# A change to a kernel

A Trainium2 kernel in raw Bass. Each change is traced through the code before it is run; then its result is given, and at the end why.

## The inputs

From the reference program:

~~~python
kernel_name = 'mk_recurrent_d1_jaxref_r4_983f5b'
_drawn_inputs = setup_inputs
def setup_inputs(seed: int=0):
    np.random.seed(seed)
    _w = jnp.asarray
    def _L0_attn_setup():
        import jax, jax.numpy as jnp
        import numpy as np
        N_HEADS = 16
        WINDOW = 128
        EPS = 1e-06
        NEG_INF = -1e+30
        def _l2norm(t):
            n = jnp.sqrt(jnp.sum(t * t, axis=-1, keepdims=True))
            return t / jnp.maximum(n, EPS)
        key = jax.random.key(seed)
        ks = jax.random.split(key, 5)
        B, T, D = (2, 512, 256)
        scale = 1.0 / np.sqrt(D)
        return {'x': jax.random.normal(ks[0], (B, T, D), dtype=jnp.float32), 'Wq': jax.random.normal(ks[1], (D, D), dtype=jnp.float32) * scale, 'Wk': jax.random.normal(ks[2], (D, D), dtype=jnp.float32) * scale, 'Wv': jax.random.normal(ks[3], (D, D), dtype=jnp.float32) * scale, 'Wo': jax.random.normal(ks[4], (D, D), dtype=jnp.float32) * scale}
    _L0_attn_in = _L0_attn_setup()
    def _L0_ffn_setup():
        import jax, jax.numpy as jnp
        import numpy as np
        BLOCK = 16
        _GRID = jnp.array([0.0, 0.5, 1.0, 1.5, 2.0, 3.0, 4.0, 6.0], dtype=jnp.float32)
        _MID = jnp.array([0.25, 0.75, 1.25, 1.75, 2.5, 3.5, 5.0], dtype=jnp.float32)
        def fp4_quant_dequant(x):
            shape = x.shape
            xb = x.reshape(shape[:-1] + (shape[-1] // BLOCK, BLOCK))
            scale = jnp.max(jnp.abs(xb), axis=-1, keepdims=True) / 6.0
            scale = jnp.maximum(scale, jnp.float32(1e-12))
            xn = xb / scale
            idx = jnp.searchsorted(_MID, jnp.abs(xn))
            q = _GRID[idx] * jnp.sign(xn) * scale
            return q.reshape(shape)
        def fp4_linear(x, w):
            xq = fp4_quant_dequant(x)
            wq = fp4_quant_dequant(w)
            return jnp.einsum('bsk,nk->bsn', xq, wq)
        key = jax.random.key(seed)
        k1, k2, k3, k4 = jax.random.split(key, 4)
        H, I = (256, 704)
        x = jax.random.normal(k1, (4, 1024, H), dtype=jnp.float32)
        w_gate = jax.random.normal(k2, (I, H), dtype=jnp.float32) * 0.02
        w_up = jax.random.normal(k3, (I, H), dtype=jnp.float32) * 0.02
        w_down = jax.random.normal(k4, (H, I), dtype=jnp.float32) * 0.02
        return {'x': x, 'w_gate': w_gate, 'w_up': w_up, 'w_down': w_down}
    _L0_ffn_in = _L0_ffn_setup()
    _d = {'L0_attn_x': _L0_attn_in['x'], 'L0_attn_Wq': _L0_attn_in['Wq'], 'L0_attn_Wk': _L0_attn_in['Wk'], 'L0_attn_Wv': _L0_attn_in['Wv'], 'L0_attn_Wo': _L0_attn_in['Wo'], 'L0_ffn_w_gate': _L0_ffn_in['w_gate'], 'L0_ffn_w_up': _L0_ffn_in['w_up'], 'L0_ffn_w_down': _L0_ffn_in['w_down']}
    _x0 = _d['L0_attn_x']
    _d['L0_attn_x'] = jax.random.normal(jax.random.fold_in(jax.random.key(seed), 1), (2, 2048, 256), dtype=_x0.dtype)
    del _x0
    return _d
def setup_inputs(seed=0):
    import zlib
    import numpy as np
    out = dict(_drawn_inputs(seed))
    spreads = {}
    factors = {'L0_attn_Wq': 8.0,
     'L0_attn_Wk': 8.0,
     'L0_attn_Wv': 8.0,
     'L0_attn_Wo': 8.0,
     'L0_ffn_w_gate': 8.0,
     'L0_ffn_w_up': 8.0,
     'L0_ffn_w_down': 8.0}
    for name, (base, spread) in spreads.items():
        noise = np.random.default_rng([zlib.crc32(name.encode()), seed]).standard_normal(out[name].shape)
        drawn = base * np.exp(spread * noise) if base else spread * noise
        out[name] = jnp.asarray(drawn.astype(out[name].dtype))
    for name, factor in factors.items():
        out[name] = (out[name] * factor).astype(out[name].dtype)
    return out
~~~

## The kernel

This version passes the check below. Parts that the changes do not touch are left out, as marked.

~~~python
import math
from contextlib import ExitStack
import numpy as np
import concourse.bass as bass
from concourse import mybir
F32, F32R, F16, I32 = mybir.dt.float32, mybir.dt.float32r, mybir.dt.float16, mybir.dt.int32
ALU = mybir.AluOpType
ACT = mybir.ActivationFunctionType
AX = mybir.AxisListType.X
P = 128
BATCH, SEQ, D = 2, 2048, 256
HEADS, HD = 16, 16
FF = 704
QB = 16
TILES = BATCH * SEQ // P
TPB = SEQ // P
KT = D // P
FT = math.ceil(FF / P)
FP = FT * P
HALF = FF // 2
GU_ROWS = 2 * FF // P
LN_EPS, NORM_EPS, SCALE_MIN = 1e-5, 1e-6, 1e-12
STEP_BITS = 0x40800000
MAGIC_A, MAGIC_B = 1.5 * 2**21, 1.5 * 2**22
TIE = 1.0 + 2.0**-22
RSQRT_SEED = 1597463007.0
BIAS_CENTRE = 80
X_GROUP = 4
X_RING = 16
# ... lines 30 to 35 stand in the diff
    with ctx:
        def sb(name, shape, dt=F32):
            return ctx.enter_context(nc.sbuf_tensor(name, shape, dt))
        def sem(name):
            return ctx.enter_context(nc.semaphore(name))
        x_all = sb("x_all", [P, X_RING, D])
        ident = sb("ident", [P, P])
        ident16 = sb("ident16", [P, P], F16)
        wproj = [sb(f"wproj_{p}", [P, KT, 4 * D], F32R) for p in ("hi", "lo")]
# ... lines 45 to 51 stand in the diff
        qk_stack = sb("qk_stack", [P, 2 * HEADS, 4, HD], F16)
        qk_sq = sb("qk_sq", [P, 2 * HEADS, HD])
        qk_raw = sb("qk_raw", [P, 2 * HEADS, HD])
        qk_unit = sb("qk_unit", [P, 2 * HEADS, HD])
        stats = sb("stats", [P, 6])
        moments = [sb(f"moments{i}", [P, 2]) for i in range(3)]
        NS = 2 * HEADS + 1
        ss = sb("ss", [P, NS])
        rsq = [sb(f"rsq{i}", [P, NS]) for i in range(2)]
        newton = sb("newton", [P, NS])
        rstd = sb("rstd", [P, 3])
        xn = [sb(f"xn{i}", [P, D]) for i in range(2)]
        xq = [sb(f"xq{i}", [P, D]) for i in range(2)]
        class Scratch:
            def __init__(self, tag, width):
                self.amax = sb(f"{tag}_amax", [P, width // QB])
                self.scale = sb(f"{tag}_scale", [P, width // QB])
                self.wide = sb(f"{tag}_wide", [P, width // QB])
                self.rscale = sb(f"{tag}_rscale", [P, width // QB])
                self.norm = sb(f"{tag}_norm", [P, width])
                self.magic = sb(f"{tag}_magic", [P, width])
        sx, sh = Scratch("sx", D), Scratch("sh", FF)
        xnT = [[sb(f"xnT{p}{i}", [P, KT, P], F32R) for p in ("hi", "lo")] for i in range(2)]
        xqT = [[sb(f"xqT{p}{i}", [P, KT, P], F32R) for p in ("hi", "lo")] for i in range(2)]
        gate = [sb(f"gate{i}", [P, HALF]) for i in range(2)]
        h_raw = [sb(f"h_raw{i}", [P, FF]) for i in range(2)]
        h_q = [sb(f"h_q{i}", [P, FP]) for i in range(2)]
        hT = [sb(f"hT_{p}", [P, FT, P], F32R) for p in ("hi", "lo")]
        ffn_gate = [sb(f"ffn_gate{i}", [P, D]) for i in range(FG_BUFS)]
        pv_t = sb("pv_t", [P, HEADS // 4, P])
        den = sb("den", [P, HEADS])
# ... lines 83 to 89 stand in the diff
        esem = {e: sem(f"s_{e}") for e in ENG}
        s_load = {n: sem(f"s_load_{n}") for n in
                  ["wproj", "wg", "wu", "wd", "keyfac", "ident", *[f"x{i}" for i in range(X_LOADS)]]}
        s_store = [sem(f"s_store{i}") for i in range(Y_BUFS)]
        at = {("load", n): (s, 16) for n, s in s_load.items()}
        steps = {e: [] for e in [*ENG, "sync"]}
        fresh = {e: [] for e in ENG}
        def step(eng, fn, waits=(), name=None):
            fresh[eng].append((fn, [w for w in waits if w is not None], name))
        held = {e: {} for e in ENG}
        def settle(order={}):
            for eng, queued in fresh.items():
                groups, group = {}, []
                for s in queued:
                    group.append(s)
                    if s[2] is not None:
                        groups[s[2][0]] = groups.get(s[2][0], []) + group
                        if eng not in order:
                            steps[eng] += group
                        group = []
                assert not group
                if eng in order:
                    for label in order[eng].split():
                        if label[0] == "<":
                            steps[eng] += held[eng].pop(label[1:], [])
                            held[eng][label[1:]] = groups.pop(label[1:], [])
                        else:
                            steps[eng] += groups.pop(label, [])
                    assert not groups, (eng, list(groups))
                queued.clear()
        def emit(eng, engine):
            for fn, waits, name in steps[eng]:
# ... lines 122 to 126 left out
        def v(fn, waits=(), name=None): step("dve", fn, waits, name)
        def a(fn, waits=(), name=None): step("act", fn, waits, name)
        def g(fn, waits=(), name=None): step("pool", fn, waits, name)
        def pe(fn, waits=(), name=None): step("pe", fn, waits, name)
        bank_reader = [None] * BANKS
        turn = [0]
        def take(last_reader):
            b = turn[0] % BANKS
            turn[0] += 1
            free, bank_reader[b] = bank_reader[b], last_reader
            return bank[b], free
        def blocks(ap):
            return ap.rearrange("p (n b) -> p n b", b=QB)
        def per_block(ap, n):
            return ap.rearrange("p (n o) -> p n o", o=1).to_broadcast([P, n, QB])
        def quantise(tag, t, src, dst, s, src_ready, dst_free, mul):
            width = src.shape[1]
            n = width // QB
            amax, scale, wide, rscale = (z[:, 0:n] for z in (s.amax, s.scale, s.wide, s.rscale))
            norm, magic = s.norm[:, 0:width], s.magic[:, 0:width]
            k = lambda w: (f"{w}.{tag}", t)
            v(lambda e: e.tensor_reduce(amax, blocks(src), AX, ALU.max, apply_absolute_value=True),
              [src_ready, s.free], k("amax"))
            v(lambda e: e.tensor_scalar(scale, amax, 1.0 / 6.0, SCALE_MIN, ALU.mult, ALU.max),
              [k("amax")], k("scale"))
            v(lambda e: e.tensor_scalar(wide, scale, TIE, None, ALU.mult), [k("scale")], k("wide"))
            v(lambda e: e.reciprocal(rscale, wide), [k("wide")], k("rscale"))
            step(mul, lambda e: e.tensor_tensor(blocks(norm), blocks(src), per_block(rscale, n), ALU.mult),
                 [k("rscale")], k("norm"))
            v(lambda e: e.tensor_scalar(magic.bitcast(I32), norm.bitcast(I32), STEP_BITS, None,
                                        ALU.bitwise_and), [k("norm")], k("bits"))
            a(lambda e: e.activation(magic, magic, ACT.Copy, bias=MAGIC_B, scale=MAGIC_A),
              [k("bits")], k("magic"))
            step(mul, lambda e: e.tensor_tensor(norm, norm, magic, ALU.add), [k("magic")], k("up"))
            step(mul, lambda e: e.tensor_tensor(norm, norm, magic, ALU.subtract), [k("up")], k("grid"))
            step(mul, lambda e: e.tensor_tensor(blocks(dst), blocks(norm), per_block(scale, n), ALU.mult),
                 [k("grid"), dst_free], k("q"))
            s.free = k("q")
        sx.free = sh.free = None
        def transpose_split(tag, t, srcs, hi, lo, src_ready, dst_free):
            cols = P * len(srcs)
            b, free = take((f"lo.{tag}", t))
            for j, s in enumerate(srcs):
                pe(lambda e, j=j, s=s: e.transpose(b[:, j * P:(j + 1) * P], s, ident[:]),
                   [*src_ready, ("load", "ident"), free] if j == 0 else (),
                   (f"tr.{tag}", t) if j == len(srcs) - 1 else None)
            a(lambda e: e.activation(hi, b[:, 0:cols], ACT.Copy), [(f"tr.{tag}", t), dst_free], (f"hi.{tag}", t))
            v(lambda e: e.tensor_tensor(lo, b[:, 0:cols], hi.bitcast(F32), ALU.subtract),
              [(f"hi.{tag}", t)], (f"lo.{tag}", t))
        def product(out, lhs, rhs, lo, hi, kts, waits, name, free):
            terms = [(0, 0), (0, 1), (1, 0)]
            n = 0
            for kt in range(kts):
                for i, j in terms:
                    first, last = n == 0, n == kts * 3 - 1
                    pe(lambda e, i=i, j=j, kt=kt, first=first, last=last:
                       e.matmul(out, lhs[i][:, kt, :], rhs[j][:, kt, lo:hi], start=first, stop=last),
                       [*waits, free] if first else (), name if last else None)
# ... lines 185 to 235 stand in the diff
        flat = lambda z: z[:].rearrange("p k n -> p (k n)")
        per_head = lambda z, n: z.rearrange("p (h o) -> p h o", o=1).to_broadcast([P, n, HD])
        def ln_stats(t):
            m = moments[t % 3]
            v(lambda e: e.bn_stats(stats[:], x_all[:, t % X_RING, :]),
              [("load", f"x{t // X_GROUP}"), since(t - 1, "moments")], ("stats", t))
            v(lambda e: e.bn_aggr(m[:], stats[:]), [("stats", t)], ("moments", t))
            v(lambda e: e.tensor_scalar(ss[:, 2 * HEADS:NS], m[:, 1:2], LN_EPS, None, ALU.add),
              [("moments", t)], ("var", t))
        def keep_rstd(t, r, ready):
            v(lambda e: e.tensor_copy(rstd[:, t % 3:t % 3 + 1], r), [ready], ("rstd", t))
        def x_norm(t):
            m = moments[t % 3]
            v(lambda e: e.tensor_scalar(xn[t % 2][:], x_all[:, t % X_RING, :], m[:, 0:1],
                                        rstd[:, t % 3:t % 3 + 1], ALU.subtract, ALU.mult),
              [("rstd", t), since(t - 2, "tr.xn")], ("xn", t))
            quantise("x", t, xn[t % 2][:], xq[t % 2][:], sx, ("xn", t), since(t - 2, "tr.xq"), "dve")
        def x_transposes(t):
            transpose_split("xn", t, [xn[t % 2][:, k * P:(k + 1) * P] for k in range(KT)],
                            *map(flat, xnT[t % 2]), [("xn", t)], since(t - 2, "v_mm"))
            transpose_split("xq", t, [xq[t % 2][:, k * P:(k + 1) * P] for k in range(KT)],
                            *map(flat, xqT[t % 2]), [("q.x", t)], since(t - 2, "up_mm1"))
        def projections(t):
# ... lines 259 to 265 stand in the diff
            a(lambda e: e.activation(qk_raw[:], qk, ACT.Copy), [since(t - 1, "unit")], ("qk_raw", t))
            v(lambda e: e.tensor_reduce(ss[:, 0:2 * HEADS], qk_sq[:], AX, ALU.add), [("qk_sq", t)], ("ss_raw", t))
            v(lambda e: e.tensor_scalar(ss[:, 0:2 * HEADS], ss[:, 0:2 * HEADS], NORM_EPS**2, None, ALU.max),
              [("ss_raw", t)], ("ss", t))
            more = t + 2 < TILES
            if more:
                ln_stats(t + 2)
            n = NS if more else 2 * HEADS
            r, done = rsqrt("rs", t, ss[:, 0:n], n, [("ss", t), since(t + 2, "var")])
            if more:
                keep_rstd(t + 2, r[:, 2 * HEADS:NS], done)
            unit = qk_unit[:]
            v(lambda e: e.tensor_tensor(unit, qk_raw[:], per_head(r[:, 0:2 * HEADS], 2 * HEADS), ALU.mult),
              [done, ("qk_raw", t), since(t - 1, "hi_k2")], ("unit", t))
            q_, k_ = slice(0, HEADS), slice(HEADS, 2 * HEADS)
            hi = qk_stack[:, :, 0, :]
            a(lambda e: e.activation(hi, unit, ACT.Copy), [("unit", t), since(t - 1, "kT_mm")], ("hi_qk", t))
            v(lambda e: e.tensor_tensor(qk_stack[:, q_, 2, :], unit[:, q_], hi[:, q_], ALU.subtract),
              [("hi_qk", t)], ("lo_q", t))
            v(lambda e: e.tensor_tensor(qk_stack[:, k_, 1, :], unit[:, k_], hi[:, k_], ALU.subtract),
              [("hi_qk", t)], ("lo_k", t))
# ... lines 287 to 296 stand in the diff
                    ("kT", HEADS, k_slots[:, t % K_SLOTS], [("lo_k", t), ("hi_k2", t)], since(t - K_SLOTS, "scores3"))):
                b, free = take((nm, t))
                b16 = b[:].bitcast(F16).rearrange("p (h n) -> p h n", n=P)
                for pr in range(HEADS // 2):
                    src = qk_stack[:, h0 + 2 * pr:h0 + 2 * pr + 2, :, :].rearrange("p h s d -> p (h s d)")
# ... lines 302 to 308 stand in the diff
            return (0 if own < prev else 1), slice(lo, hi + 1, hi - lo)
        def scores(j, grp):
            own, pair = halves(j)
            first = j % TPB == 0
            older = (f"exp{grp - 1}", j) if grp else since(j - 1, "exp3")
            for n in range(GRP):
                e_, b_ = divmod(n, 2)
                head = grp * GRP + n
                r = slice(64 * b_, 64 * b_ + 3 * HD)
                keys = k_slots[r, j % K_SLOTS, head // 2, :]
                if first:
                    out, qs = sc[:, b_, e_, own, :], q_slots[r, j % Q_SLOTS, head // 2, :]
                else:
                    out, qs = sc[:, b_, e_], q_slots[r, pair, head // 2, :]
                pe(lambda e, out=out, keys=keys, qs=qs: e.matmul(out, keys, qs, start=True, stop=True),
                   [("qT", j), ("kT", j), older] if n == 0 else (), (f"scores{grp}", j) if n == GRP - 1 else None)
            side = slice(own, own + 1) if first else slice(0, 2)
            src = sc[:, :, :, side, :].rearrange("p b e h q -> p (b e) h q")
            dst = probs[j % P_BUFS][:, grp, :, side, :]
            a(lambda e: e.activation(dst, src, ACT.Exp),
              [(f"scores{grp}", j), since(j - P_BUFS, "pv") or ("lo.wd4", 0)], (f"exp{grp}", j))
            own_p = probs[j % P_BUFS][:, grp, :, own, :]
            prev_p = probs[j % P_BUFS][:, grp, :, 1 - own, :]
            g(lambda e: e.affine_select(out=own_p, in_=own_p, compare_op=ALU.is_ge, fill=0.0, base=0,
                                        pattern=[[0, GRP], [-1, P]], channel_multiplier=1),
              [(f"exp{grp}", j)], (f"mask_own{grp}", j))
            if not first:
                g(lambda e: e.affine_select(out=prev_p, in_=prev_p, compare_op=ALU.is_gt, fill=0.0, base=0,
                                            pattern=[[0, GRP], [1, P]], channel_multiplier=-1),
                  [(f"exp{grp}", j)], (f"mask_prev{grp}", j))
        def attend(i):
            last = i % TPB == TPB - 1
            b, free = take(("pv_t", i))
            own = halves(i)[0]
            waits = [("v_own", i), ("mask_own3", i), free]
            if not last:
                nxt = 1 - halves(i + 1)[0]
                waits += [("v_next", i + 1), ("mask_prev3", i + 1)]
            for grp in range(4):
                for part in range(1 if last else 2):
                    for n in range(GRP):
                        e_, b_ = divmod(n, 2)
                        t = i + part
                        pr = probs[t % P_BUFS][:, grp, b_ * 2 + e_, own if part == 0 else nxt, :]
                        va = vals[:, t % V_SLOTS, part, grp * GRP + n, :]
                        done = grp == 3 and n == GRP - 1 and (part == 1 or last)
                        pe(lambda e, n=n, grp=grp, pr=pr, va=va, part=part: e.matmul(
                            b[32 * n:32 * n + 32, grp * P:(grp + 1) * P], va, pr,
                            start=part == 0, stop=part == 1 or last),
                           waits, ("pv", i) if done else None)
                        waits = ()
            a(lambda e: e.activation(pv_t[:].rearrange("p g q -> p (g q)"), b[:], ACT.Copy),
              [("pv", i), since(i - 1, "pv_back")], ("pv_t", i))
        def normalise(i):
            b, free = take(("att", i))
            for grp in range(4):
                pe(lambda e, grp=grp: e.transpose(b[:, grp * P:(grp + 1) * P], pv_t[:, grp, :], ident[:]),
                   [("pv_t", i), free] if grp == 0 else (), ("pv_back", i) if grp == 3 else None)
            o = b[:].rearrange("p (h c) -> p h c", c=32)
            v(lambda e: e.reciprocal(den[:], o[:, :, HD]), [("pv_back", i)], ("den", i))
            v(lambda e: e.tensor_tensor(att[:].rearrange("p (h d) -> p h d", d=HD), o[:, :, 0:HD],
                                        per_head(den[:], HEADS), ALU.mult),
              [("den", i), since(i - 1, "tr.att")], ("att", i))
        def att_transposes(i):
            transpose_split("att", i, [att[:, k * P:(k + 1) * P] for k in range(KT)],
                            *map(flat, attT), [("att", i)], since(i - 1, "wo_mm"))
        def output(i):
            bo, free = take(("gated", i))
            product(bo[:, 0:D], attT, wproj, 3 * D, 4 * D, KT, [("lo.att", i)], ("wo_mm", i), free)
            yb = y[i % Y_BUFS]
            v(lambda e: e.tensor_tensor(yb[:], bo[:, 0:D], ffn_gate[i % FG_BUFS][:], ALU.mult),
              [("wo_mm", i), ("ffn_gate", i), since(i - Y_BUFS, "store")], ("gated", i))
            g(lambda e: e.tensor_tensor(yb[:], yb[:], x_all[:, i % X_RING, :], ALU.add), [("gated", i)], ("y", i))
# ... lines 382 to 384 left out
            nxt = i // X_GROUP + X_RING // X_GROUP
            if i % X_GROUP == X_GROUP - 1 and nxt < X_LOADS:
                load(f"x{nxt}", *xg(nxt), [("y", i)])
        def gate_up(t, half):
            lo, hi = half * HALF, (half + 1) * HALF
            bg, free = take((f"silu{half}", t))
            product(bg[:, 0:HALF], xqT[t % 2], wgu, lo, hi, KT, [("lo.xq", t), ("lo.wgu18", 0)],
                    (f"gate_mm{half}", t), free)
            bu, free = take((f"h{half}", t))
            product(bu[:, 0:HALF], xqT[t % 2], wgu, FF + lo, FF + hi, KT, (), (f"up_mm{half}", t), free)
            a(lambda e: e.activation(gate[half][:], bg[:, 0:HALF], ACT.Silu),
              [(f"gate_mm{half}", t), since(t - 1, f"h{half}")], (f"silu{half}", t))
            v(lambda e: e.tensor_tensor(h_raw[t % 2][:, lo:hi], bu[:, 0:HALF], gate[half][:], ALU.mult),
              [(f"silu{half}", t), (f"up_mm{half}", t), since(t - 2, "norm.h")], (f"h{half}", t))
        def h_quantise(t):
            quantise("h", t, h_raw[t % 2][:], h_q[t % 2][:, 0:FF], sh, ("h1", t), since(t - 2, "tr.h1"), "pool")
        def h_transposes(t):
            for part, (k0, k1) in enumerate(((0, 4), (4, FT))):
                transpose_split(f"h{part}", t, [h_q[t % 2][:, k * P:(k + 1) * P] for k in range(k0, k1)],
                                *[z[:, k0:k1, :].rearrange("p k n -> p (k n)") for z in hT],
                                [("q.h", t), ("pad_h", t % 2)], since(t - 1, "down_mm"))
        def down(t):
            b, free = take(("down", t))
            product(b[:, 0:D], hT, wdn, 0, D, FT, [("lo.h1", t), ("lo.wd4", 0)], ("down_mm", t), free)
            fg = ffn_gate[t % FG_BUFS][:]
            a(lambda e: e.activation(fg, b[:, 0:D], ACT.Copy), [("down_mm", t), since(t - FG_BUFS, "gated")], ("down", t))
        def down_silu(t):
            fg = ffn_gate[t % FG_BUFS][:]
            a(lambda e: e.activation(fg, fg, ACT.Silu), [("down", t)], ("ffn_gate", t))
        for t in (0, 1):
            ln_stats(t)
# ... lines 416 to 479 stand in the diff
            if 0 <= t - 4:
                output(t - 4)
            if 0 <= t - 1 < TILES:
                scores(t - 1, 0)
            if t < TILES:
                gate_up(t, 0)
            if 0 <= t - 1 < TILES:
                h_transposes(t - 1)
            if t < TILES:
                gate_up(t, 1)
                h_quantise(t)
            if 0 <= t - 1 < TILES:
# ... lines 492 to 494 left out
            if t + 1 < TILES:
                x_transposes(t + 1)
            if t + 2 < TILES:
                x_norm(t + 2)
            if 0 <= t - 1 < TILES:
                down(t - 1)
                scores(t - 1, 2)
            if 0 <= t - 2 < TILES:
                down_silu(t - 2)
            if 0 <= t - 3 < TILES:
                normalise(t - 3)
            if t < TILES:
                stack_transposes(t)
            if 0 <= t - 1 < TILES:
                scores(t - 1, 3)
# ... lines 510 to 515 stand in the diff
        for eng in ENG:
            n = 0
            for _, _, name in steps[eng]:
                if name is not None:
                    n += 1
                    at[name] = (esem[eng], n)
        with nc.Block() as block:
            @block.tensor
            def _(e): emit("pe", e)
            @block.vector
            def _(e): emit("dve", e)
            @block.scalar
            def _(e): emit("act", e)
            @block.gpsimd
            def _(e): emit("pool", e)
            @block.sync
            def _(e):
                emit("sync", e)
                for i in range(Y_BUFS):
                    e.wait_ge(s_store[i], 16 * len(range(i, TILES, Y_BUFS)))
def kernel(L0_attn_x, L0_attn_Wq, L0_attn_Wk, L0_attn_Wv, L0_attn_Wo, L0_ffn_w_gate, L0_ffn_w_up, L0_ffn_w_down):
# ... lines 537 to 543 stand in the diff
            [np.asarray(w).T for w in (L0_attn_Wq, L0_attn_Wk, L0_attn_Wv, L0_attn_Wo)], axis=1)),
        "wg": np.ascontiguousarray(L0_ffn_w_gate),
        "wu": np.ascontiguousarray(L0_ffn_w_up),
        "wd": np.ascontiguousarray(L0_ffn_w_down),
        "key_factors": np.exp(-slopes * offset).astype(np.float32),
        "identity": np.eye(P, dtype=np.float32),
    }
    nc = bacc.Bacc("TRN2", target_bir_lowering=False, num_devices=1)
    aps = [nc.dram_tensor(n, v.shape, mybir.dt.from_np(v.dtype), kind="ExternalInput").ap() for n, v in arrays.items()]
    out = nc.dram_tensor("out", (BATCH * SEQ, D), F32, kind="ExternalOutput").ap()
    build(nc, *aps, out)
    r = run_bass_kernel_spmd(nc, [arrays], core_ids=[0])
    return r.results[0]["out"].reshape(BATCH, SEQ, D)
~~~

## The check

Each version is built for the chip and then run in the instruction-level simulator with its race detector on. The run must end, and the outputs must be finite and agree with the reference within bounds. A version can fail by a data race, a semaphore race, a deadlock, NaN or inf, wrong values, a read of memory that it has not written, or a refusal by the build. The simulator fills memory that was never written with NaN and refuses most reads of bytes that still belong to an earlier tile.

## Change 1, to the kernel above

~~~diff
--- before.py
+++ after.py
@@ -30,6 +30,7 @@
 P_BUFS, Q_SLOTS, K_SLOTS, V_SLOTS, Y_BUFS, FG_BUFS = 3, 4, 2, 4, 3, 4
 X_LOADS = TILES // X_GROUP
 GRP = 4
+GU_LOTS = [(0, 3, "dve"), (3, 5, "pool"), (5, 7, "dve"), (7, 9, "pool"), (9, GU_ROWS, "dve")]
 BANKS = 6
 def build(nc, x_d, wproj_d, wg_d, wu_d, wd_d, keyfac_d, ident_d, out_d):
     ctx = ExitStack()
@@ -45,7 +46,8 @@
         wgu = [sb(f"wgu_{p}", [P, KT, 2 * FF], F32R) for p in ("hi", "lo")]
         wdn = [sb(f"wdn_{p}", [P, FT, D], F32R) for p in ("hi", "lo")]
         keyfac = sb("keyfac", [P, 2, HEADS])
-        probs = [sb(f"probs{i}", [P, HEADS // GRP, GRP, 2, P]) for i in range(P_BUFS)]
+        probs_all = sb("probs", [P, P_BUFS, HEADS // GRP, GRP, 2, P])
+        probs = [probs_all[:, i] for i in range(P_BUFS)]
         q_slots = sb("q_slots", [P, Q_SLOTS, HEADS // 2, P], F16)
         k_slots = sb("k_slots", [P, K_SLOTS, HEADS // 2, P], F16)
         vals = sb("vals", [P, V_SLOTS, 2, HEADS, 32])
@@ -83,7 +85,7 @@
         att = sb("att", [P, D])
         attT = [sb(f"attT_{p}", [P, KT, P], F32R) for p in ("hi", "lo")]
         y = [sb(f"y{i}", [P, D]) for i in range(Y_BUFS)]
-        stage = [b[:].rearrange("p a b c d -> p (a b c d)") for b in probs]
+        stage = probs_all[:].rearrange("p i a b c d -> p (i a b c d)")
         sc = ctx.enter_context(nc.psum_tensor("scores", [P, 2, 2, 2, P], F32))
         bank = [ctx.enter_context(nc.psum_tensor(f"bank{i}", [P, 512], F32)) for i in range(BANKS)]
         ENG = {"pe": nc.tensor, "dve": nc.vector, "act": nc.scalar, "pool": nc.gpsimd}
@@ -185,51 +187,55 @@
                     n += 1
         def rsqrt(tag, t, src, n, ready):
             k = lambda w: (f"{w}.{tag}", t)
-            r0, r1, tmp = rsq[0][:, 0:n], rsq[1][:, 0:n], newton[:, 0:n]
-            v(lambda e: e.tensor_scalar(r0.bitcast(I32), src.bitcast(I32), -0.5, RSQRT_SEED,
+            y0, z, tmp = rsq[0][:, 0:n], rsq[1][:, 0:n], newton[:, 0:n]
+            c = 3.0 / 8.0
+            v(lambda e: e.tensor_scalar(y0.bitcast(I32), src.bitcast(I32), -0.5, RSQRT_SEED,
                                         ALU.mult, ALU.add), ready, k("seed"))
-            cur, other, prev = r0, r1, k("seed")
-            for i in range(3):
-                v(lambda e, c=cur: e.tensor_tensor(tmp, c, c, ALU.mult), [prev], k(f"sq{i}"))
-                v(lambda e: e.scalar_tensor_tensor(tmp, tmp, -0.5, src, ALU.mult, ALU.mult),
-                  [k(f"sq{i}")], k(f"hx{i}"))
-                v(lambda e, c=cur, o=other: e.scalar_tensor_tensor(o, tmp, 1.5, c, ALU.add, ALU.mult),
-                  [k(f"hx{i}")], k(f"it{i}"))
-                cur, other, prev = other, cur, k(f"it{i}")
-            return cur, prev
+            v(lambda e: e.tensor_tensor(tmp, y0, y0, ALU.mult), [k("seed")], k("rs1"))
+            v(lambda e: e.tensor_tensor(tmp, tmp, src, ALU.mult), [k("rs1")], k("rs2"))
+            v(lambda e: e.scalar_tensor_tensor(tmp, tmp, -10.0 / 3.0, tmp, ALU.add, ALU.mult), [k("rs2")], k("rs3"))
+            v(lambda e: e.scalar_tensor_tensor(z, tmp, 5.0, y0, ALU.add, ALU.mult), [k("rs3")], k("rs4"))
+            v(lambda e: e.tensor_tensor(tmp, z, z, ALU.mult), [k("rs4")], k("rs5"))
+            v(lambda e: e.scalar_tensor_tensor(tmp, tmp, -0.5 * c**3, src, ALU.mult, ALU.mult), [k("rs5")], k("rs6"))
+            v(lambda e: e.scalar_tensor_tensor(y0, tmp, 1.5 * c, z, ALU.add, ALU.mult), [k("rs6")], k("root"))
+            return y0, k("root")
         def sync(fn, waits=()):
             steps["sync"].append((fn, list(waits), None))
         def load(name, dst, src, waits=()):
             sync(lambda e: e.dma_start(dst, src).then_inc(s_load[name], 16), waits)
-        stage_raw = stage[0][:, 0:GU_ROWS * D]
-        stage_dn = stage[2][:, 0:2 * FF]
-        stage_proj = stage[2][:, 2 * FF:2 * FF + KT * 4 * D]
+        n_gu, n_dn, n_pr = GU_ROWS * D, 2 * FF, KT * 4 * D
+        cuts = np.cumsum([0, n_gu, n_gu, n_dn, n_dn, n_pr, 4 * n_gu // QB, 4 * n_dn // QB])
+        gu_raw, gu_magic, dn_raw, dn_magic, pr_raw, gu_small, dn_small = (
+            stage[:, c0:c1] for c0, c1 in zip(cuts, cuts[1:]))
         xg = lambda i: (x_all[:, i * X_GROUP % X_RING:i * X_GROUP % X_RING + X_GROUP, :],
                         x_d[i * X_GROUP * P:(i + 1) * X_GROUP * P, :].rearrange("(t p) d -> p t d", p=P))
         load("x0", *xg(0))
-        load("ident", ident[:], ident_d)
+        load("wproj", pr_raw.rearrange("p (k n) -> p k n", k=KT), wproj_d.rearrange("(k p) n -> p k n", p=P))
         half_rows = FF // P
         rest = FF - half_rows * P
-        raw_t = stage_raw.rearrange("p (r d) -> p r d", d=D)
+        raw_t = gu_raw.rearrange("p (r d) -> p r d", d=D)
         load("wg", raw_t[:, 0:half_rows, :], wg_d[0:half_rows * P, :].rearrange("(r p) d -> p r d", p=P))
         load("wg", raw_t[0:rest, half_rows, :], wg_d[half_rows * P:FF, :])
         load("wu", raw_t[rest:P, half_rows, :], wu_d[0:P - rest, :])
         load("wu", raw_t[:, half_rows + 1:GU_ROWS, :], wu_d[P - rest:FF, :].rearrange("(r p) d -> p r d", p=P))
         at[("load", "wg")] = (s_load["wg"], 32)
         at[("load", "wu")] = (s_load["wu"], 32)
-        load("wproj", stage_proj.rearrange("p (k n) -> p k n", k=KT), wproj_d.rearrange("(k p) n -> p k n", p=P))
-        load("wd", stage_dn.rearrange("p (r f) -> p r f", f=FF), wd_d.rearrange("(r p) f -> p r f", p=P))
-        load("keyfac", keyfac[:], keyfac_d)
+        load("wd", dn_raw.rearrange("p (r f) -> p r f", f=FF), wd_d.rearrange("(r p) f -> p r f", p=P))
         for i in range(1, X_RING // X_GROUP):
             load(f"x{i}", *xg(i))
+        for n, dst, src in (("ident", ident, ident_d), ("keyfac", keyfac, keyfac_d)):
+            steps["act"].append((lambda e, n=n, dst=dst, src=src: e.dma_start(dst[:], src).then_inc(s_load[n], 16),
+                                 [], None))
         g(lambda e: e.memset(qk_stack[:, :, 3, :], 0.0), (), ("pad_stack", 0))
         g(lambda e: e.memset(vals[:, :, :, :, HD:32], 0.0), (), ("pad_vals", 0))
         for i in range(2):
             g(lambda e, i=i: e.memset(h_q[i][:, FF:FP], 0.0), (), ("pad_h", i))
             g(lambda e, i=i: e.memset(wdn[i][:, FT - 1, :].bitcast(F32), 0.0), (), ("pad_wdn", i))
-        v(lambda e: e.tensor_copy(ident16[:], ident[:]), [("load", "ident")], ("ident16", 0))
+        a(lambda e: e.activation(ident16[:], ident[:], ACT.Copy), [("load", "ident")], ("ident16", 0))
         for s in range(V_SLOTS):
-            v(lambda e, s=s: e.tensor_copy(vals[:, s, :, :, HD], keyfac[:]),
+            g(lambda e, s=s: e.tensor_copy(vals[:, s, 0, :, HD], keyfac[:, 0]),
+              [("pad_vals", 0), ("load", "keyfac")], ("ones", s))
+            g(lambda e, s=s: e.scalar_tensor_tensor(vals[:, s, 1, :, HD], keyfac[:, 0], 2.0**-64, keyfac[:, 1], ALU.mult, ALU.mult),
               [("pad_vals", 0), ("load", "keyfac")], ("ones", s))
         def since(t, name):
             return (name, t) if 0 <= t < TILES else None
@@ -259,7 +265,7 @@
             xT = xnT[t % 2]
             b, free = take(("qk_raw", t))
             product(b[:], xT, wproj, 0, 2 * D, KT, [("lo.xn", t), ("lo.wproj", KT - 1)], ("qk_mm", t), free)
-            bv, free = take(("v_next", t))
+            bv, free = take(("v_own", t))
             product(bv[:, 0:D], xT, wproj, 2 * D, 3 * D, KT, (), ("v_mm", t), free)
             qk = b[:].rearrange("p (h d) -> p h d", d=HD)
             a(lambda e: e.activation(qk_sq[:], qk, ACT.Square), [("qk_mm", t), since(t - 1, "ss_raw")], ("qk_sq", t))
@@ -287,10 +293,11 @@
             a(lambda e: e.activation(qk_stack[:, q_, 1, :], unit[:, q_], ACT.Copy), (), ("hi_q2", t))
             a(lambda e: e.activation(qk_stack[:, k_, 2, :], unit[:, k_], ACT.Copy), (), ("hi_k2", t))
             val = bv[:, 0:D].rearrange("p (h d) -> p h d", d=HD)
-            for j, nm in enumerate(("v_own", "v_next")):
-                v(lambda e, j=j: e.tensor_tensor(vals[:, t % V_SLOTS, j, :, 0:HD], val,
-                                                 per_head(keyfac[:, j, :], HEADS), ALU.mult),
-                  [("v_mm", t), ("ones", t % V_SLOTS), since(t - V_SLOTS, "pv")], (nm, t))
+            mine, nxt = (vals[:, t % V_SLOTS, j, :, 0:HD] for j in range(2))
+            v(lambda e: e.tensor_tensor(mine, val, per_head(keyfac[:, 0], HEADS), ALU.mult),
+              [("v_mm", t), ("ones", t % V_SLOTS), since(t - V_SLOTS, "pv")], ("v_own", t))
+            g(lambda e: e.scalar_tensor_tensor(nxt, mine, 2.0**-64, per_head(keyfac[:, 1], HEADS), ALU.mult, ALU.mult),
+              [("v_own", t)], ("v_next", t))
         def stack_transposes(t):
             for nm, h0, dst, waits, old in (
                     ("qT", 0, q_slots[:, t % Q_SLOTS], [("lo_q", t), ("hi_q2", t)], since(t - Q_SLOTS + 1, "scores3")),
@@ -302,7 +309,10 @@
                     pe(lambda e, pr=pr, src=src, b16=b16: e.transpose(b16[:, pr, :], src, ident16[:]),
                        [*waits, ("pad_stack", 0), ("ident16", 0), free] if pr == 0 else (),
                        (nm + "_mm", t) if pr == HEADS // 2 - 1 else None)
-                v(lambda e, dst=dst, b16=b16: e.tensor_copy(dst, b16), [(nm + "_mm", t), old], (nm, t))
+                if nm == "qT":
+                    v(lambda e, dst=dst, b16=b16: e.tensor_copy(dst, b16), [(nm + "_mm", t), old], (nm, t))
+                else:
+                    a(lambda e, dst=dst, b16=b16: e.activation(dst, b16, ACT.Copy), [(nm + "_mm", t), old], (nm, t))
         def halves(j):
             own, prev = j % Q_SLOTS, (j - 1) % Q_SLOTS
             lo, hi = min(own, prev), max(own, prev)
@@ -416,64 +426,70 @@
             r, done = rsqrt("ln", t, ss[:, 2 * HEADS:NS], 1, [("var", t)])
             keep_rstd(t, r, done)
         x_norm(0)
+        for kt in range(KT):
+            raw = pr_raw.rearrange("p (k n) -> p k n", k=KT)[:, kt, :]
+            a(lambda e, kt=kt, raw=raw: e.activation(wproj[0][:, kt, :], raw, ACT.Copy), [("load", "wproj")], ("hi.wproj", kt))
+            v(lambda e, kt=kt, raw=raw: e.tensor_tensor(wproj[1][:, kt, :], raw, wproj[0][:, kt, :].bitcast(F32),
+                                                       ALU.subtract), [("hi.wproj", kt)], ("lo.wproj", kt))
+        x_norm(1)
         class Staging:
             free = None
-        wst = Staging()
-        n_gu, n_dn = GU_ROWS * D, 2 * FF
-        small = stage[1][:, n_gu:n_gu + 4 * (n_gu // QB)].rearrange("p (a n) -> p a n", a=4)
-        wst.amax, wst.scale, wst.wide, wst.rscale = (small[:, i, :] for i in range(4))
-        magic_rows = (stage[0].shape[1] - n_gu) // D
-        wst.magic = stage[0][:, n_gu:n_gu + magic_rows * D]
-        lots = [(r, min(r + magic_rows, GU_ROWS)) for r in range(0, GU_ROWS, magic_rows)]
-        for i, (r0, r1) in enumerate(lots):
-            wst.norm = stage[1][:, r0 * D:r1 * D]
-            raw = stage_raw[:, r0 * D:r1 * D]
-            quantise("wgu", i, raw, raw, wst, ("load", "wg") if r1 * P <= FF else ("load", "wu"), None, "dve")
+            def __init__(self, raw, magic, small, c0, c1):
+                self.norm, self.magic = raw[:, c0:c1], magic[:, c0:c1]
+                small = small.rearrange("p (a n) -> p a n", a=4)[:, :, c0 // QB:c1 // QB]
+                self.amax, self.scale, self.wide, self.rscale = (small[:, i, :] for i in range(4))
+        settle()
+        lots = [f"wgu{i}" for i in range(len(GU_LOTS))]
+        for lot, (r0, r1, mul) in zip(lots, GU_LOTS):
+            s = Staging(gu_raw, gu_magic, gu_small, r0 * D, r1 * D)
+            quantise(lot, 0, s.norm, s.norm, s, ("load", "wg") if r1 * P <= FF else ("load", "wu"), None, mul)
+        s = Staging(dn_raw, dn_magic, dn_small, 0, n_dn)
+        quantise("wd", 0, s.norm, s.norm, s, ("load", "wd"), None, "pool")
+        settle({"dve": """amax.wgu0 scale.wgu0 wide.wgu0 rscale.wgu0 norm.wgu0 amax.wgu1 bits.wgu0 scale.wgu1
+                          wide.wgu1 rscale.wgu1 up.wgu0 grid.wgu0 q.wgu0 bits.wgu1
+                          amax.wgu2 scale.wgu2 wide.wgu2 rscale.wgu2 norm.wgu2 amax.wgu3 bits.wgu2 scale.wgu3
+                          wide.wgu3 rscale.wgu3 up.wgu2 grid.wgu2 q.wgu2 bits.wgu3
+                          amax.wgu4 scale.wgu4 wide.wgu4 rscale.wgu4 norm.wgu4 amax.wd bits.wgu4 scale.wd
+                          wide.wd rscale.wd up.wgu4 grid.wgu4 q.wgu4 bits.wd""",
+                "act": """magic.wgu0 magic.wgu1 magic.wgu2 magic.wgu3 magic.wgu4 magic.wd"""})
+        x_transposes(0)
         for kt in range(KT):
             for r0 in range(0, GU_ROWS, 4):
                 r1 = min(r0 + 4, GU_ROWS)
+                ready = [(f"q.{lot}", 0) for lot, (a0, a1, _) in zip(lots, GU_LOTS) if a0 < r1 and r0 < a1]
                 transpose_split(f"wgu{kt}{r0}", 0, [raw_t[:, r, kt * P:(kt + 1) * P] for r in range(r0, r1)],
-                                *[z[:, kt, r0 * P:r1 * P] for z in wgu], [("q.wgu", len(lots) - 1)], None)
-        for kt in range(KT):
-            raw = stage_proj.rearrange("p (k n) -> p k n", k=KT)[:, kt, :]
-            a(lambda e, kt=kt, raw=raw: e.activation(wproj[0][:, kt, :], raw, ACT.Copy), [("load", "wproj")], ("hi.wproj", kt))
-            v(lambda e, kt=kt, raw=raw: e.tensor_tensor(wproj[1][:, kt, :], raw, wproj[0][:, kt, :].bitcast(F32),
-                                                       ALU.subtract), [("hi.wproj", kt)], ("lo.wproj", kt))
-        wst.norm, wst.magic = stage[1][:, 0:n_dn], stage[1][:, n_dn:2 * n_dn]
-        quantise("wd", 0, stage_dn, stage_dn, wst, ("load", "wd"), None, "dve")
-        dq_t = stage_dn.rearrange("p (r f) -> p r f", f=FF)
-        for k0 in range(0, FT, 2):
-            b, free = take((f"lo.wd{k0}", 0))
-            for j, (k, r) in enumerate(((k, r) for k in (k0, k0 + 1) for r in range(2))):
-                w = min(P, FF - k * P)
-                pe(lambda e, j=j, k=k, r=r, w=w, b=b: e.transpose(
-                    b[0:w, j * P:(j + 1) * P], dq_t[:, r, k * P:k * P + w], ident[:]),
-                   [("q.wd", 0), free] if j == 0 else (), (f"tr.wd{k0}", 0) if j == 3 else None)
-            part = lambda k: (min(P, FF - k * P), slice((k - k0) * D, (k - k0 + 1) * D))
-            for k in (k0, k0 + 1):
-                w, c = part(k)
-                a(lambda e, k=k, w=w, c=c, b=b: e.activation(wdn[0][0:w, k, :], b[0:w, c], ACT.Copy),
-                  [(f"tr.wd{k0}", 0), ("pad_wdn", 1)], (f"hi.wd{k}", 0))
-            for k in (k0, k0 + 1):
-                w, c = part(k)
-                v(lambda e, k=k, w=w, c=c, b=b: e.tensor_tensor(
-                    wdn[1][0:w, k, :], b[0:w, c], wdn[0][0:w, k, :].bitcast(F32), ALU.subtract),
-                  [(f"hi.wd{k0 + 1}", 0)], (f"lo.wd{k0}", 0))
-        x_transposes(0)
+                                *[z[:, kt, r0 * P:r1 * P] for z in wgu], ready, None)
         settle()
+        def down_weights():
+            dq_t = dn_raw.rearrange("p (r f) -> p r f", f=FF)
+            for k0 in range(0, FT, 2):
+                b, free = take((f"lo.wd{k0}", 0))
+                for j, (k, r) in enumerate(((k, r) for k in (k0, k0 + 1) for r in range(2))):
+                    w = min(P, FF - k * P)
+                    pe(lambda e, j=j, k=k, r=r, w=w, b=b: e.transpose(
+                        b[0:w, j * P:(j + 1) * P], dq_t[:, r, k * P:k * P + w], ident[:]),
+                       [("q.wd", 0), free] if j == 0 else (), (f"tr.wd{k0}", 0) if j == 3 else None)
+                part = lambda k: (min(P, FF - k * P), slice((k - k0) * D, (k - k0 + 1) * D))
+                for k in (k0, k0 + 1):
+                    w, c = part(k)
+                    a(lambda e, k=k, w=w, c=c, b=b: e.activation(wdn[0][0:w, k, :], b[0:w, c], ACT.Copy),
+                      [(f"tr.wd{k0}", 0), ("pad_wdn", 1)], (f"hi.wd{k}", 0))
+                for k in (k0, k0 + 1):
+                    w, c = part(k)
+                    v(lambda e, k=k, w=w, c=c, b=b: e.tensor_tensor(
+                        wdn[1][0:w, k, :], b[0:w, c], wdn[0][0:w, k, :].bitcast(F32), ALU.subtract),
+                      [(f"hi.wd{k0 + 1}", 0)], (f"lo.wd{k0}", 0))
         ORDER = {
-            "dve": """stats moments var ss_raw ss v_own seed.rs v_next sq0.rs gated hx0.rs
-                      it0.rs lo.h0 sq1.rs lo.h1 hx1.rs it1.rs sq2.rs hx2.rs it2.rs unit rstd
+            "dve": """stats moments var ss_raw ss v_own seed.rs gated rs1.rs <up.x rs2.rs <grid.x
+                      rs3.rs <q.x rs4.rs rs5.rs rs6.rs root.rs unit rstd lo.h0 lo.h1
                       h0 h1 amax.h scale.h lo_q wide.h lo_k rscale.h
-                      xn amax.x scale.x lo.xn wide.x lo.xq rscale.x norm.x bits.x bits.h den att
-                      qT kT lo.att up.x grid.x q.x""",
-            "act": """<exp3 qk_sq qk_raw exp0 hi.h0 hi.h1 silu0 silu1 ffn_gate
-                      hi_qk exp1 pv_t hi_q2 hi_k2 hi.xn hi.xq exp2 magic.h magic.x down hi.att""",
-            "pool": """<mask_own2 <mask_prev2 <mask_own3 <mask_prev3 y mask_own0 mask_prev0
+                      xn amax.x scale.x lo.xn wide.x lo.xq rscale.x bits.h norm.x bits.x den att
+                      qT lo.att""",
+            "act": """<exp3 qk_sq qk_raw exp0 hi.h0 hi.h1 hi_qk silu0 silu1 ffn_gate
+                      exp1 pv_t hi_q2 hi_k2 hi.xn hi.xq exp2 magic.h magic.x kT down hi.att""",
+            "pool": """<mask_own2 <mask_prev2 <mask_own3 <mask_prev3 v_next y mask_own0 mask_prev0
                        norm.h mask_own1 mask_prev1 up.h grid.h q.h""",
         }
-        x_norm(1)
-        settle()
         for t in range(TILES + 4):
             if t < TILES:
                 projections(t)
@@ -510,6 +526,9 @@
             if 0 <= t - 3 < TILES:
                 att_transposes(t - 3)
             settle(ORDER)
+            if t == 0:
+                down_weights()
+                settle()
         for eng in ENG:
             for group in held[eng].values():
                 steps[eng] += group
@@ -537,7 +556,7 @@
     import concourse.bacc as bacc
     from concourse.bass_utils import run_bass_kernel_spmd
     slopes = 2.0 ** (-8.0 * np.linspace(0.0, 1.0, HEADS))
-    offset = np.arange(P)[:, None, None] + P * np.arange(2)[None, :, None] - BIAS_CENTRE
+    offset = np.stack([np.arange(P) - BIAS_CENTRE, np.full(P, P)], axis=1)[:, :, None]
     arrays = {
         "x": np.ascontiguousarray(L0_attn_x).reshape(BATCH * SEQ, D),
         "wproj": np.ascontiguousarray(np.concatenate(
~~~

### Trace

1. The diff, in order.
   - `GU_LOTS` cuts the 11 gate/up rows into five lots over dve and pool.
   - `probs_all` replaces three `probs` tensors; `stage` becomes one flat view.
   - `rsqrt` becomes one cubic step and one Newton step, returning `y0` in `rsq[0]`.
   - Staging gets new cuts; `ident` and `keyfac` load from the act queue.
   - `ident16` moves to act; the `vals` columns at `HD` move to pool, slot 1 through a scaled product.
   - The v bank's last reader becomes `v_own`; `v_next` becomes a pool product of `mine`.
   - `kT` evacuation moves to act.
   - The weight preparation is reordered, `down_weights` moves after t == 0, and `ORDER` changes.
   - `offset` changes, so `key_factors` changes.

2. Staging space. `n_gu` = 11*256 = 2816, `n_dn` = 1408, `n_pr` = 2*1024 = 2048, small areas 4*176 = 704 and 4*88 = 352. The sum is 5632 + 2816 + 2048 + 704 + 352 = 11552 floats. `probs_all` holds 3*4*4*2*128 = 12288. The cuts are disjoint and fit, and the total size of probs is unchanged.

3. Who loads each lot? Lots end at rows 3, 5, 7, 9, 11; `r1 * P <= FF` gives 384 and 640 waiting on wg, the rest on wu. Row 5 is shared: partitions 0 to 63 come from wg, 64 to 127 from wu. Does lot (5,7) miss wg? `amax.wgu0` on the same dve queue already waited for wg at 32, the full count of both DMAs, before `amax.wgu2` waits for wu at 32. Row 5 is complete.

4. First settle with an order. Dve labels for lots 0, 2, 4 cover amax, scale, wide, rscale, norm, bits, up, grid, q; lots 1, 3 and wd cover the five dve parts. Nothing remains for `assert not groups`. `bits.wgu1` needs pool's `norm.wgu1`, which needs `rscale.wgu1`, queued earlier on dve. `magic.wgu1` follows `magic.wgu0` on act, whose input is earlier too. No cycle appears.

5. When does `exp` overwrite staging? For j < 3 it waits `("lo.wd4", 0)`. That dve step is queued after iteration 0, behind every `lo.wgu` and `lo.wproj` on dve; its input waits on `tr.wd4`, which waits on `q.wd`. The first `exp0` is in iteration 1, and act has the `hi.wd` steps ahead of it. All readers of the staging are covered.

6. `rsqrt` algebra. With u = y0²·x, z = y0(5 + u(u − 10/3)); the cubic step is 3/8·z, and c = 3/8. The last line gives z(1.5c − 0.5c³xz²), which is Newton applied to cz. A seed error near 3.4% becomes about 1e-4, then about 1e-8. `seed.rs` of t+1 rewrites `y0` only after its wait on `ss` of t+1, a dve count later than `unit` and `rstd` of t. Closed.

7. Moved operations. Pool reads `vals` and `keyfac` in SBUF, never PSUM. `kT` on act reads the F16 bank after `kT_mm` and writes SBUF F16. The Trainium skill's PSUM page lets ScalarE read any dtype at element alignment. Act's place for `kT`, after `magic.x`, needs `hi_k2` (earlier on act) and `lo_k` (dve, before `bits.h`), so it can progress. The bank reader `("kT", t)` is still named.

8. The v bank. `bv` is now read only by `v_own` on dve; `v_next` reads `mine` from SBUF after waiting `("v_own", t)`. May `v_own` of t+4 overwrite `mine` while pool still reads it? At t = 0 and 16 no preceding attend waits on `v_next`, but `attend(t)` waits `mask_own3` of t, queued on pool after `v_next` of t, and `v_own` of t+4 waits that `pv`. The count on pool closes it.

9. Held labels. `<up.x`, `<grid.x`, `<q.x` postpone t+2's tail into the next iteration, where they precede `amax.x`. In iteration t, `x_transposes(t + 1)` needs `q.x` of t+1; iteration t−1 held it and iteration t emits it before `lo.xq`. For t = 0, `x_norm(1)` is emitted whole before the loop. No cycle.

10. Values of `vals`. Before, slot j was v times `keyfac[:, j]`, with `offset` = p + 128j − 80; the next-to-own ratio was exp(−128·slope). The masks (`key p >= query q` in own, `q > p` in next) show each query using both tiles of its window. Now `offset` is `[p - 80, 128]`, and the host line is still `np.exp(-slopes * offset).astype(np.float32)`. Thus `keyfac[:, 0]` is the old own factor and `keyfac[:, 1]` is exactly exp(−128·slope). The product `mine * keyfac[:, 1]` alone would reproduce the old next factor.

11. The code, however, computes `scalar_tensor_tensor(nxt, mine, 2.0**-64, per_head(keyfac[:, 1], HEADS), ALU.mult, ALU.mult)`, which is mine × 2⁻⁶⁴ × exp(−128·slope). Is a factor 2⁶⁴ supplied elsewhere? `offset` holds 128 with no logarithm added; `key_factors` has no multiplier; `exp` of scores carries no bias; `attend` sums both parts in one PSUM group without a scale; `normalise` divides by one `den`. The ones column at `HD` carries the same 2⁻⁶⁴, so the denominator loses the next tile equally instead of restoring it. No printed line supplies the factor.

12. Numbers: the last head has slope 2⁻⁸, so the proper ratio is exp(−0.5) ≈ 0.61, and the kernel gives 0.61 × 5.4e-20. For q = 127 in tile i, the own mask leaves only key 127; the next tile's keys 0 to 126 should dominate and vanish instead. The output becomes that one value row rather than an average over 128. Only the last tile of each batch has no next tile. At slope 1, exp(−128) underflows to zero in float32, which is harmless by comparison. Does anything become NaN? `den` keeps the own part, at least exp(−47)·exp(score), about 4e-21 times a moderate number, so the reciprocal is finite.

13. Size in the output: att goes through Wo, enlarged 8 times, and is multiplied by the silu of the FFN before x is added. A wrong att for most queries in the shallow-slope heads is not a rounding-level change.

14. Weighing: races, waits, space and ordering close in steps 2 to 9. The uncompensated 2⁻⁶⁴ acts on every schedule, in 30 of 32 tiles. Finite output with the following tile's keys dropped is the forecast.

Verdict before the run: it gives wrong values (chance of passing: 4 in 100).

### Result

The version was refused by the build.

~~~text
ValueError: I-11986: Engine Pool is invalid for TensorScalarPtr instruction. Must be DVE. A scalar_tensor_tensor runs only on the Vector engine (DVE), and the compiler refuses the program. Use nc.vector.scalar_tensor_tensor
  line 548, in build: @block.gpsimd
  line 549, in _: def _(e): emit("pool", e)
  line 126, in emit: ins = fn(engine)
  line 238, in <lambda>: g(lambda e, s=s: e.scalar_tensor_tensor(vals[:, s, 1, :, HD], keyfac[:, 0], 2.0**-64, keyfac[:, 1], ALU.mult, ALU.mult),
~~~

## Trying a fix

The message refuses `scalar_tensor_tensor` on Pool and cites line 238, the slot 1 ones column that the change queues through `g`. The `v_next` product in `projections` makes the same slip. Pool already runs `tensor_tensor`, so both can stay there. A second fault lies in the values: nothing restores the 2.0**-64 (step 11). Merely dropping it is not enough. At slope 1, exp(-128) is 0 in float32, while the proper next factor at key 0 is exp(80 - 128) = exp(-48); against exp(-47) for own key 127 it matters. A repair has to apply exp(-128*slope) without forming it. Two products with exp(-64*slope), about 1.6e-28 at slope 1, do so, with `offset` at 64 and a counted wait between them. Moving the operation to DVE would undo the placement.

~~~diff
--- before.py
+++ after.py
@@ -236,6 +236,8 @@
             g(lambda e, s=s: e.tensor_copy(vals[:, s, 0, :, HD], keyfac[:, 0]),
               [("pad_vals", 0), ("load", "keyfac")], ("ones", s))
-            g(lambda e, s=s: e.scalar_tensor_tensor(vals[:, s, 1, :, HD], keyfac[:, 0], 2.0**-64, keyfac[:, 1], ALU.mult, ALU.mult),
-              [("pad_vals", 0), ("load", "keyfac")], ("ones", s))
+            g(lambda e, s=s: e.tensor_tensor(vals[:, s, 1, :, HD], keyfac[:, 0], keyfac[:, 1], ALU.mult),
+              [("pad_vals", 0), ("load", "keyfac")], ("ones_half", s))
+            g(lambda e, s=s: e.tensor_tensor(vals[:, s, 1, :, HD], vals[:, s, 1, :, HD], keyfac[:, 1], ALU.mult),
+              [("ones_half", s)], ("ones", s))
         def since(t, name):
             return (name, t) if 0 <= t < TILES else None
@@ -297,6 +299,8 @@
             v(lambda e: e.tensor_tensor(mine, val, per_head(keyfac[:, 0], HEADS), ALU.mult),
               [("v_mm", t), ("ones", t % V_SLOTS), since(t - V_SLOTS, "pv")], ("v_own", t))
-            g(lambda e: e.scalar_tensor_tensor(nxt, mine, 2.0**-64, per_head(keyfac[:, 1], HEADS), ALU.mult, ALU.mult),
-              [("v_own", t)], ("v_next", t))
+            g(lambda e: e.tensor_tensor(nxt, mine, per_head(keyfac[:, 1], HEADS), ALU.mult),
+              [("v_own", t)], ("v_half", t))
+            g(lambda e: e.tensor_tensor(nxt, nxt, per_head(keyfac[:, 1], HEADS), ALU.mult),
+              [("v_half", t)], ("v_next", t))
         def stack_transposes(t):
             for nm, h0, dst, waits, old in (
@@ -488,5 +492,5 @@
             "act": """<exp3 qk_sq qk_raw exp0 hi.h0 hi.h1 hi_qk silu0 silu1 ffn_gate
                       exp1 pv_t hi_q2 hi_k2 hi.xn hi.xq exp2 magic.h magic.x kT down hi.att""",
-            "pool": """<mask_own2 <mask_prev2 <mask_own3 <mask_prev3 v_next y mask_own0 mask_prev0
+            "pool": """<mask_own2 <mask_prev2 <mask_own3 <mask_prev3 v_half v_next y mask_own0 mask_prev0
                        norm.h mask_own1 mask_prev1 up.h grid.h q.h""",
         }
@@ -557,5 +561,5 @@
     from concourse.bass_utils import run_bass_kernel_spmd
     slopes = 2.0 ** (-8.0 * np.linspace(0.0, 1.0, HEADS))
-    offset = np.stack([np.arange(P) - BIAS_CENTRE, np.full(P, P)], axis=1)[:, :, None]
+    offset = np.stack([np.arange(P) - BIAS_CENTRE, np.full(P, P // 2)], axis=1)[:, :, None]
     arrays = {
         "x": np.ascontiguousarray(L0_attn_x).reshape(BATCH * SEQ, D),
~~~

Every Pool product is now a `tensor_tensor`, and values and ones column both carry exp(-64*slope) twice, so the next tile keeps its weight. The new label `v_half` stands in `ORDER`, directly before `v_next`, and the counts are taken from the final lists. No space is added. The in-place second products wait for the first. What remains is a race or wrong value elsewhere in this wide change that the refusal hid; the trace's steps 2 to 9 make that less likely. Chance of passing: 85 in 100.

The patched version passed the check.

The run confirms that the build accepts the `tensor_tensor` calls on Pool and that the whole patched version meets the check; it was not run on a chip. It cures the engine fault for the check and keeps the products on Pool. It gives up the single `v_next` step for two dependent ones. No run tested the split exponent alone, so how large an error the old factor made is not shown. The code shows no other place to mend.

## Why change 1 failed

An engine rule decides the case, apart from where the operands lie: a `scalar_tensor_tensor` has to be issued on DVE. The rule comes from the message. Before the change both `v_own` and `v_next` were `tensor_tensor` products on DVE and the ones columns were copies there, so no such call stood on Pool.

The second fault is in values, and no run showed it by itself: a factor of 2⁻⁶⁴ needs its inverse somewhere, and no intermediate factor may underflow where the whole product does not.

On a chip. The build refuses this version, so no program exists and nothing reaches a chip.

The trace in hindsight. Step 7 is where the trace fell short: "Pool reads `vals` and `keyfac` in SBUF, never PSUM." That sentence is true, but the step checked only the memory of the operands and took for granted that Pool accepts the instruction. The change passes `e.scalar_tensor_tensor(...` to `g` in two places, where the kernel before it gave Pool `tensor_tensor`, `affine_select` and `memset`; that called for a check of the instruction itself.

Step 14 forecast a finite output with wrong values; the build refused the version, so there was no output. The 2⁻⁶⁴ of step 11 is a second fault by the printed arithmetic, though the build stopped before any value was computed. The patched version drops it and applies `keyfac[:, 1]`, now exp(-64·slope), twice.

Steps 10 and 12 err at slope 1. The single product cannot reproduce the old next factor once exp(-128) has underflowed, and this is not harmless: for q = 127 the ratio of the next tile's key 0 to own key 127 should be exp(-1), about 0.37 before the scores.

To carry over. When a change moves work to Pool, check that Pool accepts each instruction, apart from whether its operands lie in SBUF; here `scalar_tensor_tensor` was refused on Pool while plain `tensor_tensor` was accepted.
